# A change to a kernel

A Trainium2 kernel in raw Bass. Each change is traced through the code before it is run; then its result is given, and at the end why.

## The inputs

From the reference program:

~~~python
kernel_name = 'mk_decoder_postln_d1_seqx_r8_986c12'
~~~

The reference program's inputs, by name, type and shape:

~~~text
x: float32 [8, 128, 512]
ctx_4096: float32 [8, 128, 512]
mask_BxSxS2_ff0: float32 [8, 128, 128]
L0_attn_w_qkv: float32 [1536, 512]
L0_attn_b_qkv: float32 [1536]
L0_attn_w_out: float32 [512, 512]
L0_attn_b_out: float32 [512]
L0_xattn_wq: float32 [512, 4096]
L0_xattn_wk: float32 [512, 1024]
L0_xattn_wv: float32 [512, 1024]
L0_xattn_wo: float32 [4096, 512]
L0_ffn_gate_w: float32 [512, 8]
L0_ffn_up_w: float32 [512, 1024]
L0_ffn_down_w: float32 [1024, 512]
L0_ffn_fc1_w: float32 [512, 256]
L0_ffn_fc2_w: float32 [256, 512]
L0_ffn_expert_w: float32 [256, 256]
L0_ffn_ln_gamma: float32 [512]
L0_ffn_ln_beta: float32 [512]
~~~

## The kernel

This version passes the check below. Parts that the changes do not touch are left out, as marked.

~~~python
from contextlib import ExitStack
import concourse.bass as bass
from concourse import mybir
F32 = mybir.dt.float32
F32R = mybir.dt.float32r
ALU = mybir.AluOpType
ACT = mybir.ActivationFunctionType
AX = mybir.AxisListType
P = 128
B = 8
S = 128
D = 512
C = D // P
NT = B * S
HALF = NT // 2
HS = 32
DH = D // HS
HG = 4
NG = 8
EPS = 1e-5
PASSES = ((0, 0), (0, 1), (1, 0))
def product(eng, out, stationary, moving, first, last):
    for n, (i, j) in enumerate(PASSES):
        mm = eng.matmul(out, stationary[i], moving[j], start=first and n == 0,
                        stop=last and n == len(PASSES) - 1)
    return mm
# ... lines 27 to 40 left out
class Turn:
    def __init__(self, nc, ctx, name, x_nat, ident, power):
        sb = lambda s, shape: ctx.enter_context(nc.sbuf_tensor(f"{name}_norm_{s}", shape, F32))
        sem = lambda s: ctx.enter_context(nc.semaphore(f"{name}_norm_{s}"))
        self.x, self.ident, self.power = x_nat, ident, power
        self.xT = self.banks = None
        self.stats, self.moments, self.rstd = sb("stats", [P, B, 6]), sb("moments", [P, B, 2]), sb("rstd", [P, B])
        self.s_stats, self.s_moments, self.s_var, self.s_rstd = sem("stats"), sem("moments"), sem("var"), sem("rstd")
        self.s_row, self.s_tp, self.s_hi, self.s_lo = sem("row"), sem("tp"), sem("hi"), sem("lo")
    def statistics(self, eng, b):
        eng.bn_stats(self.stats[:, b, :], self.x[:, b, :]).then_inc(self.s_stats, 1)
    def variances(self, eng, half):
        eng.wait_ge(self.s_stats, 4 * half + 4)
        for b in range(4 * half, 4 * half + 4):
            eng.bn_aggr(self.moments[:, b, :], self.stats[:, b, :]).then_inc(self.s_moments, 1)
        eng.wait_ge(self.s_moments, 4 * half + 4)
        var = self.moments[:, 4 * half:4 * half + 4, 1]
        eng.tensor_scalar(var, var, EPS, None, ALU.add).then_inc(self.s_var, 1)
    def normalise(self, eng, half):
        eng.wait_ge(self.s_rstd, half + 1)
        for b in range(4 * half, 4 * half + 4):
            eng.tensor_scalar(self.x[:, b, :], self.x[:, b, :], self.moments[:, b, 0:1], self.rstd[:, b:b + 1],
                              ALU.subtract, ALU.mult).then_inc(self.s_row, 1)
    def roots(self, eng, half):
        eng.wait_ge(self.s_var, half + 1)
        rows = slice(4 * half, 4 * half + 4)
        eng.tensor_tensor(self.rstd[:, rows], self.moments[:, rows, 1], self.power.broadcast_to([P, 4]),
                          ALU.pow).then_inc(self.s_rstd, 1)
    def transpose(self, eng, b):
        eng.wait_ge(self.s_row, b + 1)
        n = len(self.banks)
        if b >= n:
            eng.wait_ge(self.s_lo, b - n + 1)
        for c in range(C):
            mm = eng.transpose(self.banks[b % n][:, c * S:(c + 1) * S], self.x[:, b, c * P:(c + 1) * P], self.ident)
        mm.then_inc(self.s_tp, 1)
# ... lines 77 to 79 left out
    def hi(self, eng, b):
# ... lines 81 to 83 left out
    def lo(self, eng, b):
        eng.wait_ge(self.s_hi, b + 1)
        bank, out = self._tile(b, 1)
        eng.tensor_tensor(out, bank, self._tile(b, 0)[1].bitcast(F32), ALU.subtract).then_inc(self.s_lo, 1)
class FirstPieces:
    RING = 5
    PIECES = [("w", j) for j in range(5)] + [("ctx", c) for c in range(C)] + [("w", 5)] + \
             [("ctx", C + c) for c in range(C)]
    def __init__(self, nc, ctx, stage, ctxT_d, wq_d, wk_d, wv_d):
        self.stage, self.ctxT_d = stage, ctxT_d
        self.w_d = [wq_d[0, :, j, :] for j in range(HG)] + [wk_d[0], wv_d[0]]
        self.s_piece = [ctx.enter_context(nc.semaphore(f"first_piece{i}")) for i in range(self.RING)]
    def load(self, eng, n):
        kind, j = self.PIECES[n]
        src = self.w_d[j] if kind == "w" else self.ctxT_d[:, j % C, j // C * HALF:(j // C + 1) * HALF]
        eng.dma_start(self.stage[:, n % self.RING, :], src).then_inc(self.s_piece[n % self.RING], 16)
class NextWeights:
    RING = 5
    PIECES = [("exp", 0), ("fc2", 0), ("fc2", 1)] + [("up", c) for c in range(2 * C)] + [("fc1", c) for c in range(2)]
    BASE = {"exp": 0, "fc2": 1, "fc1": 3}
    def __init__(self, nc, ctx, stage, w, cT, sources):
        sem = lambda s: ctx.enter_context(nc.semaphore(f"next_{s}"))
        self.stage, self.w, self.sources = stage, w, sources
        self.up = [t.rearrange("p c (h n) -> p (c h) n", h=2) for t in cT]
        self.s_piece = [sem(f"piece{i}") for i in range(self.RING)]
        self.s_hi, self.s_lo = sem("hi"), [sem("lo_pool"), sem("lo_vector")]
    def place(self, kind, j, lo):
        return self.up[lo][:, j, :] if kind == "up" else self.w[lo][:, self.BASE[kind] + j, :]
    def on_vector(self, n):
        return n % 3 == 2
    def wait_split(self, eng, count):
        for i in range(2):
            wait(eng, self.s_lo[i], sum(self.on_vector(n) == bool(i) for n in range(count)))
    def load(self, eng, n):
        kind, j = self.PIECES[n]
        self.wait_split(eng, n - self.RING + 1)
        eng.dma_start(self.stage[:, n % self.RING, :], self.sources[kind][:, j, :]).then_inc(self.s_piece[n % self.RING], 16)
    def hi(self, eng, n):
        eng.wait_ge(self.s_piece[n % self.RING], 16 * (n // self.RING + 1))
        eng.activation(self.place(*self.PIECES[n], 0), self.stage[:, n % self.RING, :], ACT.Copy).then_inc(self.s_hi, 1)
    def lo(self, eng, n):
        eng.wait_ge(self.s_hi, n + 1)
        eng.tensor_tensor(self.place(*self.PIECES[n], 1), self.stage[:, n % self.RING, :],
                          self.place(*self.PIECES[n], 0).bitcast(F32), ALU.subtract)\
           .then_inc(self.s_lo[self.on_vector(n)], 1)
# ... lines 129 to 170 stand in the diff
        AHEAD = 12
        def pieces_with(i):
            return [AHEAD + i] if i < C else [AHEAD + C + i - Q_DONE - 1] if 0 <= i - Q_DONE - 1 < C else []
        @block.sync
        def _(eng):
            for n, piece in enumerate(pieces):
                if n >= RING:
                    eng.wait_ge(s_lo, n - RING + 1)
                src = xT_d if piece[0] == "x" else wqkv_d
                eng.dma_start(slots[n % RING], src[:, piece[1], piece[2] * D:(piece[2] + 1) * D])\
                   .then_inc(s_piece[n % RING], 16)
# ... lines 182 to 200 stand in the diff
                eng.wait_ge(s_piece[n % RING], 16 * (n // RING + 1))
                if pieces[n][0] == "w" and pieces[n][2] == 2:
                    eng.wait_ge(s_acc, Q_DONE)
                eng.activation(place(pieces[n], 0), slots[n % RING], ACT.Copy).then_inc(s_hi, 1)
            def tile_hi(i):
                kind, m, h = order[i]
# ... lines 207 to 213 stand in the diff
                eng.activation(dst, src, ACT.Copy).then_inc(s_vhi, 1)
            for n in range(AHEAD):
                piece_hi(n)
            for i in range(len(order)):
                for n in pieces_with(i):
                    piece_hi(n)
                tile_hi(i)
        @block.tensor
        def _(eng):
            def chunk(i, c):
                kind, m, h = order[i]
                if kind == "qk":
                    eng.wait_ge(s_lo, max(at["w", c, m // C], at["x", c, h]) + 1)
                    st = [weights(m // C, c, j)[:, m % C * P:(m % C + 1) * P] for j in range(2)]
                    mv = [t[:, c, h * HALF:(h + 1) * HALF] for t in xT]
                else:
                    eng.wait_ge(s_lo, at["w", c, 2] + 1)
                    st = [t[:, c, m * S:(m + 1) * S] for t in xT]
                    mv = [weights(2, c, j) for j in range(2)]
                mm = product(eng, acc[i % BANKS][:, :], st, mv, c == 0, c == C - 1)
                if c == C - 1:
                    mm.then_inc(s_acc, 1)
# ... lines 236 to 238 left out
            for i in range(BANKS, len(order)):
# ... lines 240 to 243 left out
        def _(eng):
            def piece_lo(n):
                eng.wait_ge(s_hi, n + 1)
                eng.tensor_tensor(place(pieces[n], 1), slots[n % RING], place(pieces[n], 0).bitcast(F32),
                                  ALU.subtract).then_inc(s_lo, 1)
            def tile(i):
                kind, m, h = order[i]
                eng.wait_ge(s_acc, i + 1)
                if i >= 2:
                    eng.wait_ge(s_vlo, i - 1)
                out = val[:, i % 2, :]
                if i == 0:
                    eng.wait_ge(s_bias, 32)
                if kind == "v":
                    eng.tensor_tensor(out, acc[i % BANKS][:, :], bv[:, :], ALU.add).then_inc(s_val, 1)
                elif m < C:
                    eng.tensor_scalar(out, acc[i % BANKS][:, :], bqk[:, m:m + 1], DH ** -0.5,
                                      ALU.add, ALU.mult).then_inc(s_val, 1)
                else:
                    eng.tensor_scalar(out, acc[i % BANKS][:, :], bqk[:, m:m + 1], None,
                                      ALU.add).then_inc(s_val, 1)
            for n in range(AHEAD):
                piece_lo(n)
            for i in range(len(order)):
# ... lines 268 to 284 stand in the diff
                eng.tensor_tensor(lo, src, hi.bitcast(F32), ALU.subtract).then_inc(s_vlo, 1)
                if i % 2 == 1 and i // 2 in range(2, 2 + B):
# ... lines 287 to 297 stand in the diff
        sem = lambda name: ctx.enter_context(nc.semaphore("B_" + name))
        wout = [sb("wout" + s, [P, C, D], F32R) for s in ("h", "l")]
        prob = sb("prob", [P, 4, HG * S])
        pT = [sb("pT" + s, [P, 2, HG * S], F32R) for s in ("h", "l")]
        top = sb("top", [P, 2, HG])
        carrier = sb("carrier", [P, 1])
        ntop = sb("ntop", [P, 4, HG])
        total = sb("total", [P, HS])
        rden = sb("rden", [P, HS])
        ohl = sb("ohl", [P, 16, DH])
        o = sb("o", [P, HS, DH])
        oT = [sb("oT" + s, [P, C, S], F32R) for s in ("h", "l")]
        wst = sb("wst", [P, D])
        sc = [pb("sc0"), pb("sc1")]
# ... lines 312 to 318 stand in the diff
        s_ot, s_ohi, s_olo, s_y, s_z = sem("ot"), sem("ohi"), sem("olo"), sem("y"), sem("z")
# ... lines 320 to 357 stand in the diff
                eng.dma_start(wst[:, :], wout_d[:, c, :]).then_inc(s_wst, 16)
            norm.roots(eng, 0)
        @block.scalar
        def _(eng):
            def step(b, G):
                n = NG * b + G
                if G in (0, 4) and follows(b):
                    eng.wait_ge(s_pv, n - LV)
                    wait(eng, s_oadd, 2 * b - 2 + G // 4)
                    eng.activation(ohl[:, :, :],
                                   ov[G // 4][:, :].rearrange("p (h t d) -> p h t d", t=2, d=DH)[:, :, 1, :],
                                   ACT.Copy).then_inc(s_ohl, 1)
                if G == 6 and follows(b):
                    eng.wait_ge(s_ot, b)
                    wait(eng, s_y, b - 1)
                    eng.activation(oT[0][:, :, :], ot[:, :].rearrange("p (c s) -> p c s", c=C),
                                   ACT.Copy).then_inc(s_ohi, 1)
                if live(b, G, LT):
                    eng.wait_ge(s_tp, n - LT + 1)
                    wait(eng, s_pv, n - LT - 1)
                    eng.activation(pT[0][:, G % 2, :], tp[G % 2][:, :], ACT.Copy).then_inc(s_phi, 1)
                if live(b, G):
                    eng.wait_ge(s_ntop, n + 1)
                    if G % 4 == 0:
                        wait(eng, s_rden, 2 * b - 1 + G // 4)
                    for h in range(HG):
                        e = prob[:, G % 4, h * S:(h + 1) * S]
# ... lines 385 to 391 stand in the diff
            loop(eng, step)
        @block.tensor
        def _(eng):
            def step(b, G):
# ... lines 396 to 406 stand in the diff
                    eng.wait_ge(s_phi, m + 1)
                    eng.wait_ge(s_plo, m + 1)
                    if g % 4 == 0:
                        wait(eng, s_oadd, 2 * bb - 1 + g // 4)
                    for h in range(HG):
# ... lines 412 to 418 stand in the diff
                                        start=False, stop=True)
                    mm.then_inc(s_pv, 1)
                if live(b, G, LT):
                    m = n - LT
                    eng.wait_ge(s_exp, m + 1)
                    wait(eng, s_phi, m - 1)
                    wait(eng, s_plo, m - 1)
                    for h in range(HG):
                        mm = eng.transpose(tp[G % 2][:, h * S:(h + 1) * S],
                                           prob[:, (G - LT) % 4, h * S:(h + 1) * S], ident)
                    mm.then_inc(s_tp, 1)
                if G == 5 and follows(b):
                    eng.wait_ge(s_o, 2 * b)
                    wait(eng, s_olo, b - 1)
                    for c in range(C):
                        mm = eng.transpose(ot[:, c * P:(c + 1) * P],
                                           o[:, 8 * c:8 * c + 8, :].rearrange("p h d -> p (h d)"), ident)
                    mm.then_inc(s_ot, 1)
                if G == 0 and follows(b - 1):
# ... lines 438 to 440 left out
                    eng.wait_ge(s_wlo, C)
                    for c in range(C):
                        mm = product(eng, yb[:, :], [t[:, c, :] for t in oT], [t[:, c, :] for t in wout],
                                     c == 0, c == C - 1)
                    mm.then_inc(s_y, 1)
            loop(eng, step)
        @block.vector
        def _(eng):
            def step(b, G):
                n = NG * b + G
                if live(b, G):
                    eng.wait_ge(s_sc, n + 1)
                    wait(eng, s_tp, n - 3)
                    eng.memset(carrier[:, :], 0.0)
# ... lines 455 to 461 stand in the diff
                    eng.tensor_scalar(ntop[:, G % 4, :], top[:, G % 2, :], -1.0, None, ALU.mult).then_inc(s_ntop, 1)
                if G in (0, 4) and live(b, G, 1):
                    half = 1 - G // 4
                    eng.wait_ge(s_exp, n)
                    eng.reciprocal(rden[:, 16 * half:16 * half + 16],
# ... lines 467 to 482 stand in the diff
                    eng.wait_ge(s_phi, m + 1)
                    eng.tensor_tensor(pT[1][:, G % 2, :], tp[G % 2][:, :], pT[0][:, G % 2, :].bitcast(F32),
                                      ALU.subtract).then_inc(s_plo, 1)
                if G == 6 and follows(b):
# ... lines 487 to 502 stand in the diff
                    if G == 5:
# ... lines 504 to 510 stand in the diff
    NS = G * B
    RING = first.RING
    STEPS = {0: (0, 1), 1: (2,), 2: (3, 4), 3: (5,)}
    K, V, TILES = 4, 5, 6
    PER = 10
    with ExitStack() as ctx:
        sb = lambda name, shape, dt=F32: ctx.enter_context(nc.sbuf_tensor("C_" + name, shape, dt))
        pb = lambda name: ctx.enter_context(nc.psum_tensor("C_" + name, [P, D], F32))
        sem = lambda name: ctx.enter_context(nc.semaphore("C_" + name))
        pair = lambda name, shape: [sb(name + s, shape, F32R) for s in ("h", "l")]
        q = pair("q", [P, Q, NT])
        k = sb("k", [P, B, 2, S], F32R)
        v = pair("v", [P, B, P])
        wo = pair("wo", [P, Q, D])
        o = pair("o", [P, Q * S])
        pT = pair("pT", [P, Q * S])
        prob = sb("prob", [P, 2, Q * S])
        t1 = sb("t1", [P, 2, D])
        t2 = sb("t2", [P, 2, D])
# ... lines 530 to 532 left out
        top, ntop = sb("top", [P, 2, Q]), sb("ntop", [P, 2, Q])
        total, rden = sb("total", [P, 2, Q]), sb("rden", [P, 2, Q])
        sc = ctx.enter_context(nc.psum_tensor("C_sc", [P, 2, 2, 2, S], F32))
        tp, ov, yb, vp = pb("tp"), pb("ov"), pb("yb"), pb("vp")
        pj = [pb("pj0"), pb("pj1")]
        s_const = sem("const")
        s_piece = first.s_piece
        s_whi, s_wlo, s_wolo = sem("whi"), sem("wlo"), [sem("wolo0"), sem("wolo1")]
        s_chi, s_clo = sem("chi"), sem("clo")
        s_pj, s_cos, s_sin, s_sum, s_qhi, s_qlo = sem("pj"), sem("cos"), sem("sin"), sem("sum"), sem("qhi"), sem("qlo")
        s_vt, s_vp, s_vhi, s_vlo = sem("vt"), sem("vp"), sem("vhi"), sem("vlo")
        s_sc, s_top, s_ntop, s_exp, s_rden, s_norm = sem("sc"), sem("top"), sem("ntop"), sem("exp"), sem("rden"), sem("norm")
        s_tp, s_phi, s_plo, s_pv, s_ohi, s_olo = sem("tp"), sem("phi"), sem("plo"), sem("pv"), sem("ohi"), sem("olo")
        s_y, s_add, s_masked = sem("y"), sem("add"), sem("masked")
        NX = 2 * C
        FIRST = NX + TILES
        vt = t2[:, V % 2, :]
        norm.xT, norm.banks = xT, [tp, ov, yb, vp]
        block = ctx.enter_context(nc.Block())
        def live(g, s, lag=0):
# ... lines 553 to 566 left out
        def where(H_half, j):
            cols = slice(H_half * HALF, (H_half + 1) * HALF)
# ... lines 569 to 579 left out
        def next_pieces(g, s):
            first = 2 * (B * g + s - NS + 4) if isinstance(g, int) else -1
# ... lines 582 to 587 left out
        def _(eng):
# ... lines 589 to 596 left out
            def cycle(g, last=False):
                for j in range(Q if last else PER):
# ... lines 599 to 608 left out
                    src = wo_d[bass.ds(g, 1), :, j, :] if j < Q else \
# ... lines 610 to 624 left out
        def _(eng):
# ... lines 626 to 644 left out
            def step(g, s):
                n = B * g + s
                H = half_cycle(g, s)
                u, half = s % 4, 1 - s // 4
                if live(g, s, 2):
                    eng.wait_ge(s_tp, n - 1)
                    wait(eng, s_pv, n - 2)
                    eng.activation(pT[0][:, :], tp[:, :], ACT.Copy).then_inc(s_phi, 1)
                if u == 0 and live(g, s):
                    value_hi(H - 1, 1 - half)
                if projects(g, s):
                    for j in STEPS.get(u - 1, ()):
                        if j < V:
                            tile_hi(H, half, j)
                early = isinstance(g, int) and B * g + s >= NS - 4
                if early:
                    output_hi(g, s)
                if live(g, s):
                    eng.wait_ge(s_ntop, n + 1)
                    wait(eng, s_rden, n - 1)
                    for h in range(Q):
                        e = prob[:, s % 2, h * S:(h + 1) * S]
                        last = eng.activation(e, e, ACT.Exp, bias=ntop[:, s % 2, h:h + 1], scale=1.0,
                                              accum_out=total[:, s % 2, h:h + 1])
                    last.then_inc(s_exp, 1)
                if not early:
                    output_hi(g, s)
                for what in splits(g, s):
                    landed(eng, g, what)
                    if what[0] == "wo":
                        wait(eng, s_y, B * g)
                    else:
                        eng.wait_ge(s_pj, TILES * (2 * g + 1) + what[1] + 1)
                    eng.activation(split_target(what)[0], stage[:, slot(what), :], ACT.Copy).then_inc(s_whi, 1)
                if projects(g, s) and u == 3:
                    value_out(H)
                for n in next_pieces(g, s):
                    if n == 0:
                        eng.wait_ge(s_pj, 2 * TILES * G)
                    weights.hi(eng, n)
# ... lines 685 to 707 left out
        def _(eng):
            def project(H, g, half, j):
# ... lines 710 to 718 left out
                cols = slice(half * HALF, (half + 1) * HALF)
                for c in range(C):
                    mm = product(eng, pj[j % 2][:, :], [t[:, j, c * P:(c + 1) * P] for t in w],
                                 [t[:, c, cols] for t in (xT if j < K else cT)], c == 0, c == C - 1)
                mm.then_inc(s_pj, 1)
            def turn_values(H):
                eng.wait_ge(s_vt, H + 1)
                wait(eng, s_vlo, H)
                for t in range(4):
                    mm = eng.transpose(vp[:, t * P:(t + 1) * P], vt[:, t * S:(t + 1) * S], ident)
                mm.then_inc(s_vp, 1)
            def step(g, s):
                n = B * g + s
                H = half_cycle(g, s)
                u, half = s % 4, 1 - s // 4
# ... lines 734 to 898 left out
            def step(g, s):
                n = B * g + s
                H = half_cycle(g, s)
                u, half = s % 4, 1 - s // 4
                if live(g, s, 1):
                    eng.wait_ge(s_rden, n)
                    e = prob[:, (s - 1) % 2, :].rearrange("p (h s) -> p h s", h=Q)
                    eng.tensor_tensor(e, e, rden[:, (s - 1) % 2, :].unsqueeze(2).broadcast_to([P, Q, S]),
                                      ALU.mult).then_inc(s_norm, 1)
                if isinstance(g, int) and n == NS - B + 6:
                    next_norm.roots(eng, 0)
                if projects(g, s):
                    for j in STEPS.get(u - 1, ()):
                        if j < V:
                            tile_lo(H, half, j)
                for what in splits(g, s):
                    if what not in (("wo", 0), ("wo", 1)):
                        kind, j = what
                        eng.wait_ge(s_whi, TILES + PER * g + (j if kind == "wo" else Q + j) + 1)
                        hi, lo = split_target(what)
                        eng.tensor_tensor(lo, stage[:, slot(what), :], hi.bitcast(F32),
                                          ALU.subtract).then_inc(s_wolo[1] if kind == "wo" else s_wlo, 1)
                if projects(g, s):
                    for j in STEPS[u]:
                        if j < V:
                            tile_sum(H, j)
                for n in next_pieces(g, s):
                    if not weights.on_vector(n):
                        weights.lo(eng, n)
# ... lines 928 to 942 left out
def feed_forward(nc, down_d, gate_d, gamma_d, beta_d, power, xT, w, stage, x2, norm, weights, out_d):
    M = 8
    L = 2
    E = 8
    RING = 5
    MT = M + L
    BANKS = 3
    with ExitStack() as ctx:
        sb = lambda name, shape, dt=F32: ctx.enter_context(nc.sbuf_tensor("D_" + name, shape, dt))
        pb = lambda name: ctx.enter_context(nc.psum_tensor("D_" + name, [P, D], F32))
        sem = lambda name: ctx.enter_context(nc.semaphore("D_" + name))
        pair = lambda name, shape: [sb(name + s, shape, F32R) for s in ("h", "l")]
# ... lines 955 to 974 left out
        s_hi, s_lo, s_ghi, s_glo = sem("hi"), sem("lo"), sem("ghi"), sem("glo")
# ... lines 976 to 981 left out
        norm.xT, norm.banks = xT, [dn[0], dn[1], rt, gt]
        block = ctx.enter_context(nc.Block())
        tiles = [("lat", l, 0) for l in range(L)] + [(kind, m, h) for h in range(2)
                 for kind, m in [("up", m) for m in range(M)] + [("fc1", l) for l in range(L)]]
# ... lines 986 to 1006 left out
        def _(eng):
# ... lines 1008 to 1015 left out
            def tile_hi(i):
                t = tiles[i]
                hi = dest(t)[0]
# ... lines 1019 to 1063 left out
        def _(eng):
            def tile(i):
# ... lines 1066 to 1073 left out
                if kind == "lat":
                    for e in range(L):
                        mm = product(eng, out, [t[:, e * 256 + m * P:e * 256 + (m + 1) * P] for t in tile_of("exp", 0)],
                                     tile_of("fc2", e), e == 0, e == L - 1)
                else:
                    for c in range(C):
# ... lines 1080 to 1083 left out
                        mm = product(eng, out, st, [t[:, c, h * HALF:(h + 1) * HALF] for t in xT], c == 0, c == C - 1)
                mm.then_inc(s_acc, 1)
            def sequence(b):
                h, tok, here = b // 4, slice(b * S, (b + 1) * S), slice(b % 4 * S, (b % 4 + 1) * S)
# ... lines 1088 to 1090 left out
                for c in range(C):
                    eng.matmul(gt[:, 0:2 * E], xT[0][:, c, tok], ghl[:, c, :], start=c == 0, stop=False)
                    mm = eng.matmul(gt[:, 0:E], xT[1][:, c, tok], ghl[:, c, 0:E], start=False, stop=c == C - 1)
# ... lines 1094 to 1102 left out
                for l in range(L):
                    mm = product(eng, rt[:, :], [t[:, M + l, here] for t in hT], wlat[l],
# ... lines 1105 to 1126 left out
        def _(eng):
            def piece_lo(n):
                eng.wait_ge(s_hi, n + 1)
                hi, lo = (t[:, n, :] for t in wdown)
# ... lines 1131 to 1139 left out
            def tile_lo(i):
                t = tiles[i]
                hi, lo = dest(t)
                eng.wait_ge(s_thi, i + 1)
                src = sq[:, rank(i) % 2, :] if t[0] == "up" else acc[i % BANKS][:, :]
                eng.tensor_tensor(lo, src, hi.bitcast(F32), ALU.subtract).then_inc(s_tlo, 1)
            def sequence(b):
                eng.wait_ge(s_gcopy, b + 1)
                eng.tensor_tensor(logit[:, :], gt[:, 0:E], glo[:, :], ALU.add).then_inc(s_logit, 1)
# ... lines 1149 to 1151 left out
                eng.tensor_tensor(route[:, :], best[:, 0:1], best[:, 1:2], ALU.add).then_inc(s_route, 1)
# ... lines 1153 to 1155 left out
                eng.scalar_tensor_tensor(out=z[:, :], in0=rt[:, :], scalar=route[:, 0:1], in1=shared[:, :],
                                         op0=ALU.mult, op1=ALU.add).then_inc(s_z, 1)
# ... lines 1158 to 1160 left out
                eng.scalar_tensor_tensor(out=zg[:, :], in0=z[:, :], scalar=moments[:, 0:1], in1=gamma[:, :],
                                         op0=ALU.subtract, op1=ALU.mult).then_inc(s_gamma, 1)
# ... lines 1163 to 1165 left out
                eng.scalar_tensor_tensor(out=x2[:, b, :], in0=zg[:, :], scalar=rstd[:, 0:1], in1=x2[:, b, :],
                                         op0=ALU.mult, op1=ALU.add).then_inc(s_res, 1)
# ... lines 1168 to 1177 left out
            eng.tensor_tensor(ghl[:, :, E:2 * E], gate[:, :].rearrange("p (c e) -> p c e", c=C),
                              ghl[:, :, 0:E].bitcast(F32), ALU.subtract).then_inc(s_glo, 1)
            for n in range(M):
                piece_lo(n)
                square(L + n)
                if n == 1:
                    for b in range(4, B):
                        norm.lo(eng, b)
# ... lines 1186 to 1188 left out
            for i in range(L + M, len(tiles)):
# ... lines 1190 to 1192 left out
                if tiles[i][0] == "up":
                    square(i)
                    if tiles[i - 1][0] == "up":
                        tile_lo(i - 1)
                else:
                    if tiles[i - 1][0] == "up" and i >= L + MT:
# ... lines 1199 to 1203 left out
        def _(eng):
            norm.roots(eng, 1)
            eng.wait_ge(s_small, 48)
            for b in range(B):
                eng.wait_ge(norm.s_tp, b + 1)
                eng.tensor_tensor(x2[:, b, :], x2[:, b, :], beta[:, :], ALU.add).then_inc(s_beta, 1)
            for count in range(1, 2 * B + 1):
                inverse_root(eng, moments[:, :], rstd[:, :], power, ln_sems, count)
def decoder_layer(nc, x_nat, xT0, ctxT, mask, wqkvT, bqk, bv, woutT, bout, wq, wk, wv, wo, gate, up, down, fc1, fc2,
                  expT, gamma, beta, alibi_d, trig, ident_d, out):
    with ExitStack() as ctx:
        sb = lambda name, shape, dt=F32: ctx.enter_context(nc.sbuf_tensor(name, shape, dt))
        ident = sb("ident", [P, P])
        power = sb("power", [P, 1])
        x1 = sb("x", [P, B, D])
        norms = [Turn(nc, ctx, n, x1, ident[:, :], power[:, :]) for n in ("first", "second")]
# ... lines 1220 to 1237 stand in the diff
        attend_cross(nc, first, wq, wk, wv, wo, mask, trig, ident[:, :], xT, cT, w, stage, x1, norms[0], norms[1], weights)
        feed_forward(nc, down, gate, gamma, beta, power[:, :], xT, w, stage, x1, norms[1], weights, out)
def tables():
    import numpy as np
    slopes = (1.0 / np.power(np.float32(2.0), np.arange(1, HS + 1, dtype=np.float32) * np.float32(8 / HS))).astype(np.float32)
    bias = slopes[:, None] * np.arange(1 - S, 1, dtype=np.float32)[None, :]
    causal = np.arange(S)[:, None] >= np.arange(S)[None, :]
    alibi = np.where(causal[:, None, :], bias[None], np.float32(-1e9)).astype(np.float32)
    inv = (1.0 / np.float32(10000.0) ** (np.arange(0, P, 2, dtype=np.float32) / np.float32(P))).astype(np.float32)
    angle = (np.arange(S, dtype=np.float32)[:, None] * inv[None, :]).astype(np.float32).T
# ... lines 1248 to 1252 left out
    return alibi, trig, np.eye(P, dtype=np.float32)
def kernel(**inputs):
# ... lines 1255 to 1258 left out
    rows = lambda w: w.reshape(-1, P, w.shape[1]).transpose(1, 0, 2)
    spread = lambda v: np.broadcast_to(v[None, :], (P, v.shape[0]))
    pre, xp, fp = "L0_attn_", "L0_xattn_", "L0_ffn_"
    alibi, trig, ident = tables()
    bqkv = a[pre + "b_qkv"]
    arrays = {
        "x_nat": a["x"].transpose(1, 0, 2),
        "xT": rows(a["x"].reshape(NT, D).T),
        "ctxT": rows(a["ctx_4096"].reshape(NT, D).T),
        "mask": a["mask_BxSxS2_ff0"].transpose(1, 0, 2),
        "wqkvT": rows(a[pre + "w_qkv"].T),
        "bqk": bqkv[:2 * D].reshape(2 * C, P).T,
        "bv": spread(bqkv[2 * D:]),
        "woutT": rows(a[pre + "w_out"].T),
        "bout": spread(a[pre + "b_out"]),
# ... lines 1274 to 1296 left out
~~~

## The check

Each version is built for the chip and then run in the instruction-level simulator with its race detector on. The run must end, and the outputs must be finite and agree with the reference within bounds. A version can fail by a data race, a semaphore race, a deadlock, NaN or inf, wrong values, a read of memory that it has not written, or a refusal by the build. The simulator fills memory that was never written with NaN and refuses most reads of bytes that still belong to an earlier tile.

## Change 1, to the kernel above

~~~diff
--- before.py
+++ after.py
@@ -129,42 +129,77 @@
 def wait(eng, sem, value):
     if not isinstance(value, int) or value > 0:
         eng.wait_ge(sem, value)
-def load_heads(eng, b, pair, q, k, qs, kd, s_load):
-    cs, tok = slice(4 * pair, 4 * pair + 4), bass.ts(b, S)
-    eng.dma_start(qs[:, cs, :].bitcast(F32), q[:, cs, tok].bitcast(F32)).then_inc(s_load[pair], 16)
-    for r in range(8):
-        rows = slice(r * DH, (r + 1) * DH)
-        eng.dma_start(kd[rows, cs, r, :].bitcast(F32), k[rows, cs, tok].bitcast(F32)).then_inc(s_load[pair], 16)
-def project_self(nc, xT_d, wqkv_d, bqk_d, bv_d, alibi_d, x_d, bout_d, ident_d, ident, power, q, k, vhl, slots,
-                 x1, qs, kd, s_load):
+class SelfHeads:
+    RING = 3
+    TILES = 4 * C
+    PARTS = 8
+    PAIRS = HS // 4
+    def __init__(self, nc, ctx):
+        sb = lambda name, shape, dt=F32R: ctx.enter_context(nc.sbuf_tensor("heads_" + name, shape, dt))
+        sem = lambda name: ctx.enter_context(nc.semaphore("heads_" + name))
+        dram = lambda name: nc.dram_tensor("heads_" + name, (HS // 2, 2, 2, DH, NT), F32).ap()
+        self.q_d, self.k_d = dram("q_d"), dram("k_d")
+        self.q = [sb(f"q{i}", [P, self.PAIRS, S]) for i in range(2)]
+        self.k = [sb(f"k{i}", [P, self.PAIRS, 2 * S]) for i in range(2)]
+        self.causal = sb("causal", [P, S], F32)
+        self.s_store = [sem(f"stored{i}") for i in range(self.RING)]
+        self.s_load = [sem(f"loaded{i}") for i in range(2)]
+        self.s_clear, self.s_bias, self.s_causal = sem("clear"), sem("bias"), sem("causal")
+    def wait_stored(self, eng, tiles):
+        for r in range(self.RING):
+            wait(eng, self.s_store[r], 32 * len(range(r, tiles, self.RING)))
+    def store(self, eng, i, m, half, tile):
+        where = (self.q_d if m < C else self.k_d)[4 * (m % C):4 * (m % C) + 4, :, :, :, half * HALF:(half + 1) * HALF]
+        for t in range(2):
+            eng.dma_start(where[:, :, t].rearrange("j s d n -> (j s) d n"), tile[:, t, :].bitcast(F32))\
+               .then_inc(self.s_store[i % self.RING], 16)
+    def load(self, eng, b, i):
+        pairs, tok = slice(self.PAIRS * i, self.PAIRS * (i + 1)), slice(b * S, (b + 1) * S)
+        both = lambda d, s: d[pairs, s, :, :, tok].rearrange("j t d n -> (t d) j n")
+        high = lambda d, s: d[pairs, s, 0, :, tok].rearrange("j d n -> d j n")
+        for s in range(2):
+            r, cols = 3 * DH * s, slice(s * S, (s + 1) * S)
+            for dst, src in ((self.q[i][r:r + 2 * DH, :, :], both(self.q_d, s)),
+                             (self.q[i][r + 2 * DH:r + 3 * DH, :, :], high(self.q_d, s)),
+                             (self.k[i][r:r + DH, :, cols], high(self.k_d, s)),
+                             (self.k[i][r + DH:r + 3 * DH, :, cols], both(self.k_d, s))):
+                eng.dma_start(dst.bitcast(F32), src).then_inc(self.s_load[i], 16)
+    def loaded(self, eng, b, i):
+        eng.wait_ge(self.s_load[i], 16 * self.PARTS * (b + 1))
+def project_self(nc, xT_d, wqkv_d, bqk_d, bv_d, alibi_d, x_d, bout_d, ident_d, ident, power, vhl, stage, x1, heads):
     RING = 8
-    NX = C * 2
-    NW = C * 3
     pieces = [(kind, c, 0) for c in range(C) for kind in ("x", "w")] + \
              [("w", c, 1) for c in range(C)] + [("x", c, 1) for c in range(C)] + \
              [("w", c, 2) for c in range(C)]
     at = {p: n for n, p in enumerate(pieces)}
-    tiles = [("qk", m, h) for h, part in ((0, 0), (0, 1), (1, 0), (1, 1)) for m in range(part * C, part * C + C)] + \
+    order = [("qk", m, h) for h, part in ((0, 0), (0, 1), (1, 0), (1, 1)) for m in range(part * C, part * C + C)] + \
             [("v", b, 0) for b in range(B)]
-    order = tiles
+    QK = heads.TILES
     Q_DONE = 3 * C
     BANKS = 4
     with ExitStack() as ctx:
         sb = lambda name, shape, dt=F32: ctx.enter_context(nc.sbuf_tensor("A_" + name, shape, dt))
         sem = lambda name: ctx.enter_context(nc.semaphore("A_" + name))
         xT = [sb("xT" + s, [P, C, NT], F32R) for s in ("h", "l")]
+        w = [sb("w" + s, [P, 2, C, D], F32R) for s in ("h", "l")]
+        rest = sb("rest", [P, RING - FirstPieces.RING, D])
+        slots = [stage[:, n, :] for n in range(FirstPieces.RING)] + \
+                [rest[:, n, :] for n in range(RING - FirstPieces.RING)]
         bout = sb("bout", [P, D])
         bqk = sb("bqk", [P, 2 * C])
         bv = sb("bv", [P, D])
         val = sb("val", [P, 2, D])
+        tile_hl = sb("tile_hl", [P, heads.RING, 2, D], F32R)
+        flat = sb("flat", [P, 32])
+        flat_hl = sb("flat_hl", [P, 2, 32], F32R)
         acc = [ctx.enter_context(nc.psum_tensor(f"A_acc{i}", [P, D], F32)) for i in range(BANKS)]
         s_piece = [sem(f"piece{i}") for i in range(RING)]
-        s_ident, s_alibi, s_x, s_zero = (sem(n) for n in ("ident", "alibi", "x", "zero"))
+        s_ident, s_alibi, s_x, s_flat = (sem(n) for n in ("ident", "alibi", "x", "flat"))
         s_bias, s_hi, s_lo, s_acc = sem("bias"), sem("hi"), sem("lo"), sem("acc")
         s_val, s_vhi, s_vlo = sem("val"), sem("vhi"), sem("vlo")
         block = ctx.enter_context(nc.Block())
         def weights(part, c, lo):
-            return kd[:, (0 if part == 1 else C) + c, 4 * lo:4 * lo + 4, :].rearrange("p r s -> p (r s)")
+            return w[lo][:, part % 2, c, :]
         def place(piece, lo):
             kind, c, n = piece
             return weights(n, c, lo) if kind == "w" else xT[lo][:, c, n * D:(n + 1) * D]
@@ -182,19 +217,35 @@
                 if n == RING:
                     eng.dma_start(bqk[:, :], bqk_d).then_inc(s_bias, 16)
                     eng.dma_start(bv[:, :], bv_d).then_inc(s_bias, 16)
+                    eng.dma_start(heads.causal[:, :], alibi_d[:, NG - 1, (HG - 1) * S:HG * S]).then_inc(s_alibi, 16)
+                    eng.dma_start(flat[:, :], alibi_d[S - 1].rearrange("g (a x) -> (g a) x", x=32)).then_inc(s_alibi, 16)
                 if n == AHEAD:
                     eng.dma_start(ident, ident_d).then_inc(s_ident, 16)
                     eng.dma_start(bout[:, :], bout_d).then_inc(s_x, 16)
                     eng.dma_start(x1[:, :, :], x_d).then_inc(s_x, 16)
-            eng.wait_ge(s_lo, len(pieces))
-            for n in range(NG):
-                eng.dma_start(slots[n], alibi_d[:, n, :]).then_inc(s_alibi, 16)
-            eng.wait_ge(s_zero, 1)
-            eng.wait_ge(s_vhi, 4 * C)
-            eng.wait_ge(s_vlo, 4 * C)
-            load_heads(eng, 0, 0, q, k, qs, kd, s_load)
+            eng.wait_ge(heads.s_clear, 4)
+            eng.wait_ge(s_flat, 2)
+            for i in range(2):
+                for t in range(2):
+                    eng.dma_start(heads.k[i][6 * DH + t:6 * DH + t + 1, :, :].bitcast(F32),
+                                  flat_hl[64 * i:64 * i + 64, t, :].bitcast(F32)).then_inc(heads.s_bias, 16)
+            for i in range(QK):
+                kind, m, h = order[i]
+                eng.wait_ge(s_vhi, i + 1)
+                eng.wait_ge(s_vlo, i + 1)
+                heads.store(eng, i, m, h, tile_hl[:, i % heads.RING, :, :])
+                if i == QK // 2 + 2:
+                    heads.wait_stored(eng, QK // 2)
+                    for j in range(2):
+                        heads.load(eng, 0, j)
+            heads.wait_stored(eng, QK)
+            eng.wait_ge(s_vhi, len(order))
+            eng.wait_ge(s_vlo, len(order))
             eng.wait_ge(s_ident, 16)
-            eng.wait_ge(s_alibi, 16 * NG)
+            eng.wait_ge(heads.s_bias, 64)
+            eng.wait_ge(heads.s_causal, 1)
+            for j in range(2):
+                heads.loaded(eng, 0, j)
         @block.scalar
         def _(eng):
             def piece_hi(n):
@@ -207,7 +258,9 @@
                 eng.wait_ge(s_val, i + 1)
                 src = val[:, i % 2, :]
                 if kind == "qk":
-                    dst = (q if m < C else k)[:, 2 * (m % C), h * HALF:(h + 1) * HALF]
+                    if i >= heads.RING:
+                        eng.wait_ge(heads.s_store[i % heads.RING], 32 * (i // heads.RING))
+                    dst = tile_hl[:, i % heads.RING, 0, :]
                 else:
                     dst = vhl[:, m, :, 0:DH]
                     src = src.rearrange("p (h d) -> p h d", d=DH)
@@ -268,17 +321,22 @@
                 for n in pieces_with(i):
                     piece_lo(n)
                 tile(i)
-                if i == 4 * C:
-                    eng.memset(kd[:, 0:C, :, :].bitcast(F32), 0.0).then_inc(s_zero, 1)
         @block.gpsimd
         def _(eng):
             eng.memset(power, -0.5)
+            for i in range(2):
+                eng.memset(heads.k[i][:, :, :].bitcast(F32), 0.0).then_inc(heads.s_clear, 1)
+                eng.memset(heads.q[i][:, :, :].bitcast(F32), 1.0).then_inc(heads.s_clear, 1)
+            eng.wait_ge(s_alibi, 32)
+            eng.tensor_scalar(heads.causal[:, :], heads.causal[:, :], 1e8, 0.0, ALU.add, ALU.min).then_inc(heads.s_causal, 1)
+            eng.tensor_scalar(flat_hl[:, 0, :], flat[:, :], 0.0, None, ALU.add).then_inc(s_flat, 1)
+            eng.wait_ge(s_flat, 1)
+            eng.tensor_tensor(flat_hl[:, 1, :], flat[:, :], flat_hl[:, 0, :].bitcast(F32), ALU.subtract).then_inc(s_flat, 1)
             for i, (kind, m, h) in enumerate(order):
                 eng.wait_ge(s_vhi, i + 1)
                 src = val[:, i % 2, :]
                 if kind == "qk":
-                    t = q if m < C else k
-                    hi, lo = (t[:, 2 * (m % C) + j, h * HALF:(h + 1) * HALF] for j in range(2))
+                    hi, lo = (tile_hl[:, i % heads.RING, j, :] for j in range(2))
                 else:
                     src = src.rearrange("p (h d) -> p h d", d=DH)
                     hi, lo = vhl[:, m, :, 0:DH], vhl[:, m, :, DH:2 * DH]
@@ -287,11 +345,10 @@
                     b = i // 2 - 2
                     eng.wait_ge(s_x, 32)
                     eng.tensor_tensor(x1[:, b, :], x1[:, b, :], bout[:, :], ALU.add)
-def attend_self(nc, wout_d, ident, q, k, vhl, slots, x1, qs, kd, s_load, norm, first):
+def attend_self(nc, wout_d, ident, vhl, x1, heads, norm, first):
     LT, LV = 2, 4
     NS = B * NG
     PAIR = NG // 2
-    LOADS = 16 * (8 + 1)
     with ExitStack() as ctx:
         sb = lambda name, shape, dt=F32: ctx.enter_context(nc.sbuf_tensor("B_" + name, shape, dt))
         pb = lambda name: ctx.enter_context(nc.psum_tensor("B_" + name, [P, D], F32))
@@ -312,7 +369,7 @@
         tp = [pb("tp0"), pb("tp1")]
         ov = [pb("ov0"), pb("ov1")]
         ot, yb = pb("ot"), pb("yb")
-        s_zero, s_wst, s_whi, s_wlo = sem("zero"), sem("wst"), sem("whi"), sem("wlo")
+        s_wst, s_whi, s_wlo = sem("wst"), sem("whi"), sem("wlo")
         s_sc, s_top, s_ntop, s_exp = sem("sc"), sem("top"), sem("ntop"), sem("exp")
         s_tp, s_phi, s_plo, s_pv = sem("tp"), sem("phi"), sem("plo"), sem("pv")
         s_rden, s_ohl, s_oadd, s_o = sem("rden"), sem("ohl"), sem("oadd"), sem("o")
@@ -320,38 +377,25 @@
         block = ctx.enter_context(nc.Block())
         SPLIT = [(0, 4), (0, 7), (1, 1), (1, 3)]
         def live(b, G, lag=0):
-            return not isinstance(b, int) or 0 <= NG * b + G - lag < NS
+            return 0 <= NG * b + G - lag < NS
         def follows(b):
-            return not isinstance(b, int) or 1 <= b <= B
+            return 1 <= b <= B
         def loop(eng, step):
-            for b in range(3):
+            for b in range(B + 1):
                 for G in range(NG):
                     step(b, G)
-            with eng.Fori(3, B) as b:
-                for G in range(NG):
-                    step(b, G)
-            for G in range(NG):
-                step(B, G)
             step(B + 1, 0)
         @block.sync
         def _(eng):
-            def load(b, pair):
-                eng.wait_ge(s_sc, NG * (b - 1) + PAIR * (pair + 1))
-                load_heads(eng, b, pair, q, k, qs, kd, s_load)
-            eng.wait_ge(s_zero, 2)
-            load_heads(eng, 0, 1, q, k, qs, kd, s_load)
-            for b in range(1, 3):
-                for pair in range(2):
-                    load(b, pair)
-            with eng.Fori(3, B) as b:
-                for pair in range(2):
-                    load(b, pair)
-            eng.wait_ge(s_top, NS - 3)
+            for b in range(1, B):
+                for i in range(2):
+                    eng.wait_ge(s_sc, NG * (b - 1) + PAIR * (i + 1))
+                    heads.load(eng, b, i)
+            eng.wait_ge(s_sc, NS)
             for n in range(first.RING):
                 first.load(eng, n)
         @block.gpsimd
         def _(eng):
-            eng.memset(kd[:, C:C + 2, :, :].bitcast(F32), 0.0).then_inc(s_zero, 1)
             for c in range(C):
                 if c:
                     eng.wait_ge(s_wlo, c)
@@ -385,7 +429,7 @@
                         last = eng.activation(e, e, ACT.Exp, bias=ntop[:, G % 4, h:h + 1], scale=1.0,
                                               accum_out=total[:, HG * G + h:HG * G + h + 1])
                     last.then_inc(s_exp, 1)
-                if isinstance(b, int) and (b, G) in SPLIT:
+                if (b, G) in SPLIT:
                     c = SPLIT.index((b, G))
                     eng.wait_ge(s_wst, 16 * (c + 1))
                     eng.activation(wout[0][:, c, :], wst[:, :], ACT.Copy).then_inc(s_whi, 1)
@@ -396,11 +440,13 @@
                 n = NG * b + G
                 if live(b, G):
                     if G % PAIR == 0:
-                        eng.wait_ge(s_load[G // PAIR], LOADS * (b + 1))
+                        heads.loaded(eng, b, G // PAIR)
                     wait(eng, s_top, n - 1)
-                    c, cols = G // 2, slice(4 * (G % 2), 4 * (G % 2) + 4)
-                    product(eng, sc[G % 2][:, :].rearrange("p (h s) -> p h s", h=HG), [qs[:, 2 * c + j, :] for j in range(2)],
-                            [kd[:, 2 * c + j, cols, :] for j in range(2)], True, True).then_inc(s_sc, 1)
+                    for i in range(2):
+                        j = 2 * (G % PAIR) + i
+                        mm = eng.matmul(sc[G % 2][:, 2 * S * i:2 * S * (i + 1)], heads.q[G // PAIR][:, j, :],
+                                        heads.k[G // PAIR][:, j, :], start=True, stop=True)
+                    mm.then_inc(s_sc, 1)
                 if live(b, G, LV):
                     g, bb = (G - LV) % NG, b if G >= LV else b - 1
                     m = n - LV
@@ -412,7 +458,7 @@
                         head = HG * g + h
                         at = (head % 16) * 2 * DH
                         out = ov[g // 4]
-                        v = vhl[:, bass.ds(bb, 1), head, :].rearrange("p a d -> p (a d)")
+                        v = vhl[:, bb, head, :]
                         eng.matmul(out[:, at:at + 2 * DH], pT[0][:, G % 2, h * S:(h + 1) * S], v,
                                    start=True, stop=False)
                         mm = eng.matmul(out[:, at:at + DH], pT[1][:, G % 2, h * S:(h + 1) * S], v[:, 0:DH],
@@ -455,7 +501,7 @@
                     for h in range(HG):
                         last = eng.tensor_tensor_reduce(
                             prob[:, G % 4, h * S:(h + 1) * S], sc[G % 2][:, h * S:(h + 1) * S],
-                            slots[G][:, h * S:(h + 1) * S], 1.0, -3e38, ALU.add, ALU.max, top[:, G % 2, h:h + 1])
+                            heads.causal[:, :], 1.0, -3e38, ALU.add, ALU.max, top[:, G % 2, h:h + 1])
                     last.then_inc(s_top, 1)
                     eng.wait_ge(s_top, n + 1)
                     wait(eng, s_exp, n - 3)
@@ -467,16 +513,16 @@
                                    total[:, 16 * half:16 * half + 16]).then_inc(s_rden, 1)
                 if G in (0, 4) and follows(b):
                     half, done = G // 4, 2 * b - 1 + G // 4
-                    heads = slice(16 * half, 16 * half + 16)
+                    rows = slice(16 * half, 16 * half + 16)
                     eng.wait_ge(s_ohl, done)
                     wait(eng, s_ot, b - 1)
-                    eng.tensor_tensor(o[:, heads, :],
+                    eng.tensor_tensor(o[:, rows, :],
                                       ov[half][:, :].rearrange("p (h t d) -> p h t d", t=2, d=DH)[:, :, 0, :],
                                       ohl[:, :, :], ALU.add).then_inc(s_oadd, 1)
                     eng.wait_ge(s_oadd, done)
                     eng.wait_ge(s_rden, done)
-                    eng.tensor_tensor(o[:, heads, :], o[:, heads, :],
-                                      rden[:, heads].unsqueeze(2).broadcast_to([P, 16, DH]),
+                    eng.tensor_tensor(o[:, rows, :], o[:, rows, :],
+                                      rden[:, rows].unsqueeze(2).broadcast_to([P, 16, DH]),
                                       ALU.mult).then_inc(s_o, 1)
                 if live(b, G, LT):
                     m = n - LT
@@ -487,16 +533,16 @@
                     eng.wait_ge(s_ohi, b)
                     eng.tensor_tensor(oT[1][:, :, :], ot[:, :].rearrange("p (c s) -> p c s", c=C),
                                       oT[0][:, :, :].bitcast(F32), ALU.subtract).then_inc(s_olo, 1)
-                if isinstance(b, int) and (b, G) in SPLIT:
+                if (b, G) in SPLIT:
                     c = SPLIT.index((b, G))
                     eng.wait_ge(s_whi, c + 1)
                     eng.tensor_tensor(wout[1][:, c, :], wst[:, :], wout[0][:, c, :].bitcast(F32),
                                       ALU.subtract).then_inc(s_wlo, 1)
                 if G == 0 and follows(b - 1):
                     eng.wait_ge(s_y, b - 1)
-                    row = x1[:, bass.ds(b - 2, 1), :].rearrange("p a d -> p (a d)")
+                    row = x1[:, b - 2, :]
                     eng.tensor_tensor(row, yb[:, :], row, ALU.add).then_inc(s_z, 1)
-                if isinstance(b, int) and b == B:
+                if b == B:
                     for i in {1: (0, 1), 5: (2, 3), 7: (4, 5, 6)}.get(G, ()):
                         eng.wait_ge(s_z, i + 1)
                         norm.statistics(eng, i)
@@ -504,7 +550,6 @@
                         norm.variances(eng, 0)
                     if G == 7:
                         norm.normalise(eng, 0)
-            eng.memset(kd[:, C + 2:2 * C, :, :].bitcast(F32), 0.0).then_inc(s_zero, 1)
             loop(eng, step)
 def attend_cross(nc, first, wq_d, wk_d, wv_d, wo_d, mask_d, trig_d, ident, xT, cT, w, stage, y, norm, next_norm, weights):
     G, Q = NG, HG
@@ -1220,18 +1265,11 @@
         stage = sb("stage", [P, FirstPieces.RING, D])
         first = FirstPieces(nc, ctx, stage, ctxT, wq, wk, wv)
         with ExitStack() as self_ctx:
-            ssb = lambda name, shape, dt=F32R: self_ctx.enter_context(nc.sbuf_tensor(name, shape, dt))
-            q, k = (ssb(n, [P, 2 * C, NT]) for n in ("q", "k"))
-            vhl = ssb("vhl", [P, B, HS, 2 * DH])
-            rest = ssb("alibi_rest", [P, NG - FirstPieces.RING, D], F32)
-            slots = [stage[:, n, :] for n in range(FirstPieces.RING)] + \
-                    [rest[:, n, :] for n in range(NG - FirstPieces.RING)]
-            qs = ssb("qs", [P, 2 * C, S])
-            kd = ssb("kd", [P, 2 * C, 8, S])
-            s_load = [self_ctx.enter_context(nc.semaphore(f"heads_loaded{i}")) for i in range(2)]
-            project_self(nc, xT0, wqkvT, bqk, bv, alibi_d, x_nat, bout, ident_d, ident[:, :], power[:, :], q, k, vhl,
-                         slots, x1, qs, kd, s_load)
-            attend_self(nc, woutT, ident[:, :], q, k, vhl, slots, x1, qs, kd, s_load, norms[0], first)
+            heads = SelfHeads(nc, self_ctx)
+            vhl = self_ctx.enter_context(nc.sbuf_tensor("vhl", [P, B, HS, 2 * DH], F32R))
+            project_self(nc, xT0, wqkvT, bqk, bv, alibi_d, x_nat, bout, ident_d, ident[:, :], power[:, :], vhl, stage,
+                         x1, heads)
+            attend_self(nc, woutT, ident[:, :], vhl, x1, heads, norms[0], first)
         xT, cT = ([sb(n + s, [P, C, NT], F32R) for s in ("h", "l")] for n in ("xT", "cT"))
         w = [sb("w" + s, [P, 6, D], F32R) for s in ("h", "l")]
         weights = NextWeights(nc, ctx, stage, w, cT, {"exp": expT, "fc2": fc2, "up": up, "fc1": fc1})
~~~

### Trace

1. Hunks in order.
   - `SelfHeads` replaces `load_heads`. It adds DRAM `q_d`/`k_d` (16,2,2,16,1024), SBUF `q[i]` [128,8,128], `k[i]` [128,8,256] and `causal`, and semaphores `s_store` x3, `s_load` x2, `s_clear`, `s_bias`, `s_causal`.
   - `project_self` gets its own `w`, `rest`, `tile_hl` (3 slots), `flat` and `flat_hl`.
   - Sync loads `causal` and `flat`, writes the bias rows, stores 16 tiles and loads batch 0.
   - Scalar `tile_hi` writes `tile_hl`. Vector drops its `kd` memset. GpSimd clears heads and builds `causal` and `flat_hl`.
   - `attend_self` drops `Fori`, its loads move to `heads.load`, and the scores become two matmuls per step.
   - Vector reads `heads.causal`, and `heads` is renamed `rows`. The allocations in `decoder_layer` follow.

2. Space. The old shared part was q and k 64 KiB, vhl 32, rest 6, qs 4 and kd 32, which is 138 KiB. The new one is q 8, k 16, causal 0.5 and vhl 32, which is 56.5 KiB. Stage A adds w 32, rest 6, tile_hl 12 and flats under 0.5, about 107 KiB before items that both versions hold. Usage shrinks.

3. Can sync stall in the piece loop while scalar waits for a store? The last piece, n=19, needs `s_lo` ≥ 12. Vector runs `piece_lo` for n<12 before any tile, and scalar runs `piece_hi` for n<12 likewise. All pieces are therefore issued before tiles matter. GpSimd waits for `s_alibi` 32, whose DMAs go out at n=8 behind `s_lo` ≥ 1, and vector needs no GpSimd result for that. There is no cycle.

4. Weight slots. `w[lo][:, part % 2, c, :]` puts part 2 over part 0. The part 0 tiles are 0–3 and 8–11, and `eng.wait_ge(s_acc, Q_DONE)` waits for 12, which covers tile 11. The lo write follows `s_hi`. Closed.

5. Ring of `tile_hl`. Tile 3 hi waits for `s_store[0]` ≥ 32, and store 0 posts 2×16. Tile 9 waits for 96, meaning stores 0, 3 and 6. Tile 15 waits for 160, meaning five stores. The lo write waits for `s_vhi`, and each store waits for both `s_vhi` and `s_vlo` ≥ i+1.

6. Could a store semaphore be met by a later store, given that 16 engines finish independently? At i=10 `wait_stored(8)` wants 96, 96, 64 with stores 8, 9 and 10 issued. Store 9 follows tile 9, whose hi waited for `s_store[0]` ≥ 96. Store 10 likewise follows 96 on slot 1, and store 8 follows 64 on slot 2. No later increment exists until the older ones are complete, so the counts are unambiguous. The final values are 6, 5 and 5 stores (192, 160, 160), which match `range(r, 16, 3)`.

7. DRAM contents. Tile m holds 8 heads, which is 4 pairs × 2 × 16 rows. `where[:, :, t]` is (4,2,16,512), viewed as (8,16,512), against SBUF [128,512]. The order is pair, side, d, the same as channel order. The j and s strides merge (4·16·NT and 2·16·NT). The SBUF side keeps its partitions in dim 0. The shapes of the two sides differ at 65536 elements each.
   The batch 0 load reads tokens 0–127, written by tiles 0–7 and awaited in step 6. The stores in flight touch tokens 512 and up. Later batches are loaded after `wait_stored(eng, QK)`.

8. Load layout. For s=0, q rows 0–31 are hi, lo and rows 32–47 are hi; k rows 0–15 are hi and rows 16–47 are hi, lo. The products are hi·hi, lo·hi and hi·lo, the three `PASSES`. For s=1 the rows are 48–95, and k goes into columns 128–255. The zeroed off-diagonal blocks keep the two heads apart. There are 8 DMAs per load, matching `PARTS = 8`.

9. Are all 128 contraction rows written? GpSimd memsets k to 0 and q to 1, and sync waits for `s_clear` 4 before any DMA into them. Rows 98–127 give 1·0. Rows 96 and 97 take bias hi and lo.

10. Bias order. `flat` row g·16+a holds 32 values, so partition-major order is head·128+column. Partitions 64i..64i+63 hold 2048 values, exactly 16 heads. The destination [1,8,256] runs pair, side, column, the same order. Row S−1 of alibi is unmasked for every column. Four DMAs make `s_bias` 64, and sync waits for it before `flat_hl` is freed. GpSimd's second op waits for `s_flat` 1, and sync waits for 2.

11. Mask. For head 31, `min(bias + 1e8, 0)` gives 0 where causal and −9e8 elsewhere. Adding −9e8 still sends exp to zero, and the diagonal is always allowed, so no row is empty. Vector reads it in the next block, after sync waited for `s_causal`.

12. Scores. At G=0, j=0,1 of `q[0]`; at G=5, j=2,3 of `q[1]`, pairs 10 and 11, heads 20–23, equal to 4G..4G+3. Output columns are 256i. Does the second `start=True` harm the first output? It clears bits across the bank but not data, and nothing accumulates in either half, so both results stand. The increment sits on the last matmul, and TensorE matmuls complete in order. The bank is reused behind `s_top` ≥ n−1, which covers vector's read of step n−2.

13. Reloading buffers. Load (b, i) waits for `s_sc` ≥ 8(b−1)+4(i+1): for b=1, i=0 that is 4, after G=0–3 read `q[0]`; for b=7, i=1 it is 56. PE waited for the previous load's full count before those matmuls, so no two loads share the semaphore in flight. PE then needs 128(b+1).

14. Unrolled loop. b runs 0..8, then `step(9, 0)`. At b=8, `live` with lags 1, 2 and 4 drains n up to 63. At b=9 only `follows(8)` holds, giving x1 row 7. `vhl[:, bb, head, :]` is [128,32] with bb from 0 to 7. `wait` skips non-positive integers.

15. Removed waits. `s_zero` guarded `kd`, which is gone. `s_top` ≥ NS−3 guarded alibi in `stage`; `stage` now has no reader in this block, and `s_sc` ≥ NS is only later than needed. Names: `heads` is no longer shadowed in vector's `step`, and no printed use of `qs`, `kd` or `slots` remains in `attend_self`.

16. New operands. The GpSimd ops touch SBUF only. The F32R bytes move by DMA as F32 bits on both sides, so HWDGE performs no cast. The matmul moving width is 256.

17. Weighing. No fault followed. The riskiest new access is the DRAM round trip, where batch 0 is read while half-1 stores are in flight; it is closed by `heads.wait_stored(eng, QK // 2)` together with scalar's per-slot `s_store` wait. What stays open is builder acceptance of differently split DMA shapes. The forecast is a pass.

Verdict before the run: it passes the check (chance of passing: 82 in 100).

### Result

The version passed the check. It also gave the right result on a Trainium2 chip.

## Why change 1 passed

A near version failed with a data race:

~~~text
RaceCondition: Serialization hazard (Pool instruction with Q7 core 6 writing SBUF partitions 96-111 then Pool instruction with Q7 core 0 writing SBUF partitions 96-111): the earlier instruction is Pool instruction #6 and engine Pool is only synchronized with Pool instructions through #4 when the current instruction issues; two Q7 cores both reading, or both writing, the same 16 SBUF partitions at the same time can corrupt data and hang the Pool engine (seen on trn2 hardware). Make the Pool engine wait for the earlier instruction's completion before it issues the current one.
Earlier instruction:
[cut]
~~~

From that version to this one:

~~~diff
--- before.py
+++ after.py
@@ -327,5 +327,5 @@
             for i in range(2):
                 eng.memset(heads.k[i][:, :, :].bitcast(F32), 0.0).then_inc(heads.s_clear, 1)
-                eng.memset(heads.q[i][6 * DH:P, :, :].bitcast(F32), 1.0).then_inc(heads.s_clear, 1)
+                eng.memset(heads.q[i][:, :, :].bitcast(F32), 1.0).then_inc(heads.s_clear, 1)
             eng.wait_ge(s_alibi, 32)
             eng.tensor_scalar(heads.causal[:, :], heads.causal[:, :], 1e8, 0.0, ALU.add, ALU.min).then_inc(heads.s_causal, 1)
~~~

The new GpSimd clears are where it could most easily have broken. `eng.memset(heads.k[i][:, :, :].bitcast(F32), 0.0)` and `eng.memset(heads.q[i][:, :, :].bitcast(F32), 1.0)` run back to back with no wait between them.

The rule comes from the message: two Q7 cores must not write the same 16 partitions in Pool instructions that no wait separates. Cores are counted from the operand's start partition. Both clears start at partition 0, so core 6 has 96-111 in each and no second core enters that range.

The near version cleared `heads.q[i][6 * DH:P, :, :]`, which starts at 96. There core 0 has 96-111, while core 6 of a full-height instruction may still be writing them. The message names exactly those cores. The pair is likely a `heads.k[i]` clear followed by the narrower `heads.q[i]` clear.

The rows added by the full clear, 0 to 95, are all overwritten by the head loads: for s=0 they fill q rows 0-47, for s=1 rows 48-95. The clear is needed there only for the core map. `eng.wait_ge(heads.s_clear, 4)` orders all four clears before those DMAs.

The trace in hindsight. The forecast was right. The recounts hold, among them 138 and 56.5 KiB, store counts 96, 96, 64, and reload waits 4 and 56.

Step 9 comes nearest to the real risk, but looks only at coverage and the `s_clear` wait. Step 16 says "The GpSimd ops touch SBUF only" and never compares the start partitions of neighbouring Pool instructions, so the hazard was passed over. Step 17 named the DRAM round trip as riskiest, which is a sound closure but not what the near version broke.

The build settles the doubt over differently split DMA shapes. The chip run also gave the right result.

To carry over. When a change adds consecutive GpSimd instructions without a wait, compare the start partitions of their operands: a slice starting at partition 96 after a full-height one puts two Q7 cores on the same 16 partitions.
